# Row fetch by pre-scaled byte offsets, with more edge pairs moved from the gather queue to the SP and ACT DMA queues

A Trainium2 kernel in raw Bass, reviewed for correctness before it was run.

## The reference

~~~python
import numpy as np
import jax
import jax.numpy as jnp
def _softmax(x, axis=-1):
    return jax.nn.softmax(x, axis=axis)
def _gelu(x):
    return jax.nn.gelu(x, approximate=True)
def _silu(x):
    return jax.nn.silu(x)
def _sigmoid(x):
    return jax.nn.sigmoid(x)
def _layernorm(x, axis=-1, eps=1e-05):
    m = jnp.mean(x, axis=axis, keepdims=True)
    v = jnp.var(x, axis=axis, keepdims=True)
    return (x - m) / jnp.sqrt(v + eps)
def _scatter_add(tgt, idx, src, axis=0):
    return tgt.at[idx].add(src)
def _segment_sum(src, seg, n):
    return jax.ops.segment_sum(src, seg, n)
kernel_name = 'mk_gnn_resnorm_d1_gnn_r8_62d724'
def setup_inputs(seed: int=0):
    np.random.seed(seed)
    _w = jnp.asarray
    def _rec_inputs():
        import jax
        import jax.numpy as jnp
        _gk = jax.random.key(seed)
        x = -0.0003929 + 0.9999 * jax.random.normal(jax.random.fold_in(_gk, 1), (8192, 256), jnp.float32)
        src = jax.random.randint(jax.random.fold_in(_gk, 2), (131072,), 0, 8192, jnp.int32)
        dst = jax.random.randint(jax.random.fold_in(_gk, 3), (131072,), 0, 8192, jnp.int32)
        _o = jnp.argsort(dst, stable=True)
        src = src[_o]
        dst = dst[_o]
        edge_attr_64 = 8.74812e-05 + 1.00005 * jax.random.normal(jax.random.fold_in(_gk, 12), (131072, 64), jnp.float32)
        return (x, src, dst, edge_attr_64)
    x, src, dst, edge_attr_64 = _rec_inputs()
    def _L0_gnn_setup():
        import math
        import jax, jax.numpy as jnp
        import numpy as np
        N, C, E, ED, B, H = (8192, 256, 131072, 64, 256, 4)
        NPG = N // B
        BN_EPS = 1e-05
        def _bn(h, gamma, beta):
            return h * (gamma / jnp.sqrt(1.0 + BN_EPS)) + beta
        key = jax.random.key(seed)
        ks = jax.random.split(key, 16)
        g = lambda k, shape, fan: (jax.random.normal(k, shape) / np.sqrt(fan)).astype(jnp.float32)
        x = jax.random.normal(ks[0], (N, C), dtype=jnp.float32)
        edge_index = jax.random.randint(ks[1], (2, E), 0, N)
        edge_attr = jax.random.normal(ks[2], (E, ED), dtype=jnp.float32)
        batch = jnp.repeat(jnp.arange(B), NPG)
        return {'x': x, 'edge_attr': edge_attr, 'w_e': g(ks[3], (ED, C), ED), 'b_e': jnp.zeros((C,), jnp.float32), 'w1': g(ks[4], (C, C), C), 'b1': jnp.zeros((C,), jnp.float32), 'w2': g(ks[5], (C, C), C), 'b2': jnp.zeros((C,), jnp.float32), 'bn1_g': jnp.ones((C,), jnp.float32), 'bn1_b': jnp.zeros((C,), jnp.float32), 'in_w': g(ks[6], (3 * C, C), C), 'in_b': jnp.zeros((3 * C,), jnp.float32), 'out_w': g(ks[7], (C, C), C), 'out_b': jnp.zeros((C,), jnp.float32), 'bn2_g': jnp.ones((C,), jnp.float32), 'bn2_b': jnp.zeros((C,), jnp.float32), 'm_w1': g(ks[8], (C, 2 * C), C), 'm_b1': jnp.zeros((2 * C,), jnp.float32), 'm_w2': g(ks[9], (2 * C, C), 2 * C), 'm_b2': jnp.zeros((C,), jnp.float32), 'bn3_g': jnp.ones((C,), jnp.float32), 'bn3_b': jnp.zeros((C,), jnp.float32), 'edge_index': edge_index, 'batch': batch}
    _L0_gnn_all = _L0_gnn_setup()
    _L0_gnn_in = {k: v for k, v in _L0_gnn_all.items() if k in ('w_e', 'b_e', 'w1', 'b1', 'w2', 'b2', 'bn1_g', 'bn1_b', 'in_w', 'in_b', 'out_w', 'out_b', 'bn2_g', 'bn2_b', 'm_w1', 'm_b1', 'm_w2', 'm_b2', 'bn3_g', 'bn3_b')}
    del _L0_gnn_all
    return {'x': x, 'src': src, 'dst': dst, 'edge_attr_64': edge_attr_64, 'L0_gnn_w_e': _L0_gnn_in['w_e'], 'L0_gnn_b_e': _L0_gnn_in['b_e'], 'L0_gnn_w1': _L0_gnn_in['w1'], 'L0_gnn_b1': _L0_gnn_in['b1'], 'L0_gnn_w2': _L0_gnn_in['w2'], 'L0_gnn_b2': _L0_gnn_in['b2'], 'L0_gnn_bn1_g': _L0_gnn_in['bn1_g'], 'L0_gnn_bn1_b': _L0_gnn_in['bn1_b'], 'L0_gnn_in_w': _L0_gnn_in['in_w'], 'L0_gnn_in_b': _L0_gnn_in['in_b'], 'L0_gnn_out_w': _L0_gnn_in['out_w'], 'L0_gnn_out_b': _L0_gnn_in['out_b'], 'L0_gnn_bn2_g': _L0_gnn_in['bn2_g'], 'L0_gnn_bn2_b': _L0_gnn_in['bn2_b'], 'L0_gnn_m_w1': _L0_gnn_in['m_w1'], 'L0_gnn_m_b1': _L0_gnn_in['m_b1'], 'L0_gnn_m_w2': _L0_gnn_in['m_w2'], 'L0_gnn_m_b2': _L0_gnn_in['m_b2'], 'L0_gnn_bn3_g': _L0_gnn_in['bn3_g'], 'L0_gnn_bn3_b': _L0_gnn_in['bn3_b']}
def reference(x, src, dst, edge_attr_64, L0_gnn_w_e, L0_gnn_b_e, L0_gnn_w1, L0_gnn_b1, L0_gnn_w2, L0_gnn_b2, L0_gnn_bn1_g, L0_gnn_bn1_b, L0_gnn_in_w, L0_gnn_in_b, L0_gnn_out_w, L0_gnn_out_b, L0_gnn_bn2_g, L0_gnn_bn2_b, L0_gnn_m_w1, L0_gnn_m_b1, L0_gnn_m_w2, L0_gnn_m_b2, L0_gnn_bn3_g, L0_gnn_bn3_b):
    import jax
    import jax.numpy as jnp
    def _L0_gnn_ref(x, edge_attr, w_e, b_e, w1, b1, w2, b2, bn1_g, bn1_b, in_w, in_b, out_w, out_b, bn2_g, bn2_b, m_w1, m_b1, m_w2, m_b2, bn3_g, bn3_b, edge_index, batch):
        import math
        import jax, jax.numpy as jnp
        import numpy as np
        N, C, E, ED, B, H = (8192, 256, 131072, 64, 256, 4)
        NPG = N // B
        BN_EPS = 1e-05
        def _bn(h, gamma, beta):
            return h * (gamma / jnp.sqrt(1.0 + BN_EPS)) + beta
        src, dst = (edge_index[0], edge_index[1])
        ea = edge_attr @ w_e + b_e
        msg = jax.nn.relu(x[src] + ea)
        agg = jax.ops.segment_sum(msg, dst, num_segments=N)
        t = x + agg
        h_local = jax.nn.relu(t @ w1 + b1) @ w2 + b2
        h_local = _bn(h_local + x, bn1_g, bn1_b)
        hd = x.reshape(B, NPG, C)
        qkv = hd @ in_w.T + in_b
        q, k, v = jnp.split(qkv, 3, axis=-1)
        dh = C // H
        rs = lambda a: a.reshape(B, NPG, H, dh).transpose(0, 2, 1, 3)
        q, k, v = (rs(q), rs(k), rs(v))
        scores = jnp.einsum('bhqd,bhkd->bhqk', q, k) / np.sqrt(dh)
        attn = jax.nn.softmax(scores, axis=-1)
        o = jnp.einsum('bhqk,bhkd->bhqd', attn, v).transpose(0, 2, 1, 3).reshape(B, NPG, C)
        h_attn = (o @ out_w.T + out_b).reshape(N, C)
        h_attn = _bn(h_attn + x, bn2_g, bn2_b)
        out = h_local + h_attn
        out = out + (jax.nn.relu(out @ m_w1 + m_b1) @ m_w2 + m_b2)
        return _bn(out, bn3_g, bn3_b)
    edge_index = jnp.stack([src, dst])
    batch0 = jnp.zeros((8192,), jnp.int32)
    x = _layernorm(x + _L0_gnn_ref(x, edge_attr_64, L0_gnn_w_e, L0_gnn_b_e, L0_gnn_w1, L0_gnn_b1, L0_gnn_w2, L0_gnn_b2, L0_gnn_bn1_g, L0_gnn_bn1_b, L0_gnn_in_w, L0_gnn_in_b, L0_gnn_out_w, L0_gnn_out_b, L0_gnn_bn2_g, L0_gnn_bn2_b, L0_gnn_m_w1, L0_gnn_m_b1, L0_gnn_m_w2, L0_gnn_m_b2, L0_gnn_bn3_g, L0_gnn_bn3_b, edge_index, batch0), axis=-1)
    return x
_drawn_inputs = setup_inputs
def setup_inputs(seed=0):
    import zlib
    import numpy as np
    out = dict(_drawn_inputs(seed))
    spreads = {'L0_gnn_b_e': (0.0, 0.1),
     'L0_gnn_b1': (0.0, 0.724),
     'L0_gnn_b2': (0.0, 0.568),
     'L0_gnn_bn1_g': (1.0, 0.2),
     'L0_gnn_bn1_b': (0.0, 0.624),
     'L0_gnn_in_b': (0.0, 0.464),
     'L0_gnn_out_b': (0.0, 0.577),
     'L0_gnn_bn2_g': (1.0, 0.554),
     'L0_gnn_bn2_b': (0.0, 0.637),
     'L0_gnn_m_b1': (0.0, 0.8),
     'L0_gnn_m_b2': (0.0, 0.697),
     'L0_gnn_bn3_g': (1.0, 0.2),
     'L0_gnn_bn3_b': (0.0, 0.8)}
    factors = {}
    for name, (base, spread) in spreads.items():
        noise = np.random.default_rng([zlib.crc32(name.encode()), seed]).standard_normal(out[name].shape)
        drawn = base * np.exp(spread * noise) if base else spread * noise
        out[name] = jnp.asarray(drawn.astype(out[name].dtype))
    for name, factor in factors.items():
        out[name] = (out[name] * factor).astype(out[name].dtype)
    return out
~~~

## The kernel before

This version passed the check below.

Parts that the change does not touch are left out, as marked.

~~~python
from contextlib import ExitStack
import concourse.bass as bass
from concourse import mybir
fp32 = mybir.dt.float32
i32 = mybir.dt.int32
ALU = mybir.AluOpType
ACT = mybir.ActivationFunctionType
AX = mybir.AxisListType
N, C, E, ED = 8192, 256, 131072, 64
H, NPG = 4, 32
DH = C // H
CC = C // 128
P = 128
TG = 8
GE = TG * P
NG = E // GE
PG = TG // 2
NP = NG * PG
IT = 32
GI = NG // IT
TI = GI * PG // 2
ND = NP // 2
NB = N // IT
NX = 7
NM = 8
NEA = 3
AHEAD = 3
SLACK = 1
BN_SCALE = 1.0 / (1.0 + 1e-5) ** 0.5
LN_EPS = 1e-5
PER = N // NG
SUB = 4
TS = TG // SUB
W = P // SUB
GW = 2 * NPG
FULL = 512
NJ = N // FULL
RB = FULL // P
V_INB, V_B1, V_B2, V_G1, V_A1, V_OB, V_G2, V_A2, V_MB1, V_MB2, V_G3, V_A3 = (
    0, 6, 8, 10, 12, 14, 16, 18, 20, 24, 26, 28)
NV = 30
NXT, NOT = 3, 2
ROWS, LOADED = 2 * P, 16
SP_ROWS, SP_TURNS, SP_LEAD = 8, 242, 9
ACT_ROWS, ACT_CYCLE, ACT_LEAD = 3, 83, 6
SCALE_TURN, FOLD_TURN, BIAS_TURN = 9, 11, 12
HEADS = {"q": (0, 1), "k": (2, 3), "sc": (4, 6), "soft": (5, 7), "v": (8, 9), "av": (11, 13)}
HEADS_EARLY = {"q": (0, 1), "k": (2, 3), "sc": (4, 5), "soft": (5, 6), "v": (7, 8), "av": (9, 10)}
def heads_base(J):
    return max(16 * J - 12, 12 * J)
BLOCKS = [(FULL * J, FULL) for J in range(12)] + [
    (6144 + 256 * n, 256) for n in range(6)] + [(7680 + 128 * n, 128) for n in range(4)]
NODES = {"w1": (0, 1), "B": (3, 5), "z": (4, 6), "m1": (7, 8, 9, 10), "m2": (11, 13),
         "T": (14, 15), "log": (15, 16), "y": (16, 17), "xn": (8, 9), "out": (17, 18)}
NODES_256 = {"w1": (0,), "B": (1,), "z": (2,), "m1": (2, 3), "m2": (4,), "T": (5,), "log": (6,),
             "y": (7,), "xn": (2,), "out": (8,)}
FIRST_256 = {12: 211, 13: 217, 14: 223, 15: 229, 16: 235, 17: 243}
NODES_128 = {
    18: {"w1": (247,), "B": (248,), "z": (249,), "m1": (249,), "m2": (250,), "T": (251,),
         "log": (252,), "y": (253,), "xn": (247,), "out": (254,)},
    19: {"w1": (250,), "B": (251,), "z": (252,), "m1": (252,), "m2": (253,), "T": (254,),
         "log": (255,), "y": (256,), "xn": (), "out": (257,)},
    20: {"w1": (254,), "B": (255,), "z": (256,), "m1": (256,), "m2": (257,), "T": (258,),
         "log": (259,), "y": (260,), "xn": (252,), "out": (261,)},
    21: {"w1": (256,), "B": (257,), "z": (258,), "m1": (258,), "m2": (259,), "T": (260,),
         "log": (260,), "y": (261,), "xn": (), "out": (262,)},
}
LASTB = 21
SUMS = {2 * n + 1: n for n in range(NG)}
TURNS = 264
CHUNKS = {"w1": CC, "B": CC, "m1": 2 * CC, "m2": CC}
def sp_turn(i):
    return 1 + i * SP_TURNS // (SP_ROWS * ROWS)
def act_turn(i):
    return 3 + i // ROWS * ACT_CYCLE + i % ROWS * (ACT_CYCLE - ACT_LEAD - 1) // ROWS
FETCHED = [2 * (sp_turn(ROWS * (n + 1) - 1) + SP_LEAD) + 1 for n in range(SP_ROWS)]
FETCHED += [2 * (act_turn(ROWS * (n + 1) - 1) + ACT_LEAD) for n in range(ACT_ROWS)]
GATHERED = [q for q in range(NP) if q not in FETCHED]
def uses(b, stage):
# ... lines 80 to 113 left out
def gnn_layer(nc, t, out):
    k = Kept()
    k.t, k.out = t, out
    k.sum_dram = nc.dram_tensor("sum_dram", (N, C), fp32, kind="Internal").ap()
    k.oT_dram = nc.dram_tensor("oT_dram", (IT, P, CC, NB), fp32, kind="Internal").ap()
    with ExitStack() as ctx:
        def sb(name, shape, dt=fp32):
            return ctx.enter_context(nc.sbuf_tensor(name, shape, dt))
        k.bank = [ctx.enter_context(nc.psum_tensor(f"bank{n}", [P, 512], fp32)) for n in range(8)]
# ... lines 123 to 141 left out
        k.xg = sb("xg", [P, NX, 2 * C])
        k.rows = sb("rows", [P, 3, 2 * C])
        k.of_rows = sb("of_rows", [P, -(-len(FETCHED) * ROWS // (P * LOADED)) * LOADED], i32)
        k.ea = sb("ea", [P, NEA, 4 * P])
        k.msg = sb("msg", [P, NM, 2 * C])
# ... lines 147 to 159 left out
        k.xn = sb("xn", [P, 2, 2, C])
        k.y = k.xn
        k.dst_g = k.h2[:, 0:2, :].rearrange("p c n -> p (c n)").bitcast(i32)
        k.dst_p = k.oT[:, 0, :, :].rearrange("p c (g t) -> p (c g) t", t=TG).bitcast(i32)
        k.gammas = k.xn[:, :, :, :].rearrange("p a b c -> p (a b) c")[:, 0:3, :]
        k.stats, k.mv = sb("stats", [P, 2, 2, 6]), sb("mv", [P, 2, 2, 2])
        k.logv, k.root = sb("logv", [P, 2, 2]), sb("root", [P, 2, 2])
        k.rstd, k.fix = sb("rstd", [P, 2]), sb("fix", [P, 2])
        program(nc, k)
def program(nc, k):
    t, EA, G, KB = k.t, k.EA, k.G, k.KB
    aggT, ident, vecT, s12 = k.aggT, k.ident, k.vecT, k.s12
    xg, ea, msg, onehot = k.xg, k.ea, k.msg, k.onehot
    with ExitStack() as ctx:
        def sem(name):
            return ctx.enter_context(nc.semaphore(name))
        s_src, s_src2, s_dstg, s_dstp = (sem(f"s_{n}_loaded") for n in (
            "src", "src_rest", "dst_groups", "dst_tiles"))
        s_we, s_vec, s_in, s_ow, s_w1, s_w2, s_m1, s_m2, s_gam = (
            sem(f"s_{n}_loaded") for n in ("we", "vectors", "in_w", "out_w", "w1", "w2",
                                           "m1", "m2", "gammas"))
        s_ber, s_kbd = sem("s_be_rows_loaded"), sem("s_kbd_cleared")
        s_ident, s_set, s_own = sem("s_ident"), sem("s_banks_set"), sem("s_setup_chain")
        s_base, s_baseT = sem("s_base_made"), sem("s_base_spread")
        s_scaled, s_fold, s_c0, s_mc = (sem(n) for n in ("s_weights_scaled", "s_v_bias_folded",
                                                         "s_c0_made", "s_m1_c0"))
        s_bias, s_spread = sem("s_biases_made"), sem("s_base_copied")
        s_of_rows = sem("s_of_rows_loaded")
        s_row = [[sem(f"s_rows_{n}_{two}") for two in range(2)] for n in range(len(FETCHED))]
        s_ea = [sem(f"s_edge_attr_{n}") for n in range(NEA)]
        s_xg = [sem(f"s_gathered_{n}") for n in range(NX)]
        s_seed, s_prod, s_msg = (sem(n) for n in ("s_x_seeded", "s_ea_product", "s_msg_made"))
        s_seg, s_agg, s_aggT, s_added = (sem(n) for n in (
            "s_group_summed", "s_agg_copied", "s_agg_transposed", "s_agg_added"))
        s_oh, s_part = sem("s_onehot_made"), sem("s_window_added")
        s_pre = [sem(f"s_agg_preloaded_{n}") for n in range(2)]
        s_xT = [sem(f"s_xT_loaded_{n}") for n in range(NXT)]
        s_qk, s_qkc, s_v, s_vc = (sem(n) for n in ("s_q_k", "s_q_k_copied", "s_v", "s_v_copied"))
        s_sc, s_dif, s_exp, s_prob, s_soft = (sem(n) for n in (
            "s_scores", "s_scores_shifted", "s_exp", "s_probs", "s_softmax_chain"))
        s_av, s_oc = sem("s_attention_out"), sem("s_attention_out_copied")
        s_ost = [sem(f"s_oT_stored_{n}") for n in range(NOT)]
        s_p1, s_h1, s_p2, s_o, s_z = (sem(n) for n in ("s_w1_product", "s_h1", "s_w2_product",
                                                       "s_out_made", "s_z"))
        s_p3, s_h2, s_p4, s_yT, s_t = (sem(n) for n in (
            "s_m1_product", "s_h2", "s_m2_product", "s_yT", "s_y_transposed"))
        s_xn = [sem(f"s_x_rows_{n}") for n in range(2)]
        s_r, s_st, s_mv, s_log, s_root, s_rs, s_y = (sem(n) for n in (
            "s_row", "s_stats", "s_variance", "s_log_variance", "s_root", "s_rstd_chain", "s_y"))
        s_out = [sem(f"s_out_stored_{n}") for n in range(2)]
        s_go = sem("s_general_go")
        g = General(sem)
        block = ctx.enter_context(nc.Block())
        x_blocks = t["x"].rearrange("(i b p) c -> i p b c", b=2, p=P)
        def cols(b):
            w = BLOCKS[b][1]
            at = 0 if w == FULL else b % 2 * 256
            return slice(at, at + w)
        def part(b):
            n0, w = BLOCKS[b]
            return n0 // FULL, slice(n0 % FULL, n0 % FULL + w)
        def rows(b, use):
            n0, w = BLOCKS[b]
            first = n0 % 256 // P
            return n0 // 256 + use, slice(first, first + min(w, 256) // P)
        def bank(b, stage):
            if b == LASTB:
                return EA[("w1", "B", "m1", "m2", "T").index(stage) % 4]
            return k.XA if b in (18, 20) else k.XN
        def row_buffer(n):
            return n % 2 if n < SP_ROWS else 2
        def load_rows(n, i, engine):
            at = (n % (P * LOADED // ROWS)) * (ROWS // LOADED) + i // LOADED
            col = n // (P * LOADED // ROWS) * LOADED
            _, of = nc.values_load_multi_w_load_instructions(
                k.of_rows[at:at + 1, col:col + LOADED], engines=(engine,), min_val=0, max_val=N - 1,
                skip_runtime_bounds_check_because="src holds numbers of rows of x")
            return of
        @block.sync
        def _(sp):
            of_row = [()]
            def fetch_row(n, i):
                if n == 0 and i == 0:
                    sp.wait_ge(s_of_rows, 16)
                if n >= 2 and i == 0:
                    sp.wait_ge(s_seed, FETCHED[n - 2] + 1)
                if i % LOADED == 0:
                    of_row[0] = load_rows(n, i, mybir.EngineType.SP)
                two, e = i // P, i % P
                sp.dma_start(k.rows[e:e + 1, row_buffer(n), two * C:(two + 1) * C],
                             t["x"][bass.ds(of_row[0][i % LOADED], 1), :]
                             ).then_inc(s_row[n][two], 16)
            def load_ea(n):
                if n >= NEA:
                    sp.wait_ge(s_prod, 2 * (n - NEA) + 2)
                sp.dma_start(ea[:, n % NEA, :], t["ea"][n, :, :]).then_inc(s_ea[n % NEA], 16)
            def load_xT(J):
                if J >= NXT:
                    last = covering((J - NXT) * FULL, (J - NXT + 1) * FULL)
                    sp.wait_ge(s_o, before(last + 1, "B"))
                for two in range(2):
                    sp.dma_start(k.xT[:, J % NXT, :, two * NB:(two + 1) * NB],
                                 t["xT"][2 * J + two, :, :, :]).then_inc(s_xT[J % NXT], 16)
            def preload(i):
                if i >= 2:
                    sp.wait_ge(s_pre[i % 2], 16 * (i // 2))
                sp.dma_start(aggT[:, :, i * NB:(i + 1) * NB],
                             t["xT"][i, :, :, :]).then_inc(s_pre[i % 2], 16)
            sp.dma_start(k.srcs[:, 0:8 * TG], t["srcs"][:, 0:8 * TG]).then_inc(s_src, 16)
            sp.dma_start(k.dst_g[:, :], t["dst_g"]).then_inc(s_dstg, 16)
            load_ea(0)
            sp.dma_start(k.of_rows[:, :], t["of_rows"]).then_inc(s_of_rows, 16)
            sp.dma_start(k.dst_p[:, :, :], t["dst_p"]).then_inc(s_dstp, 16)
            sp.dma_start(k.srcs[:, 8 * TG:], t["srcs"][:, 8 * TG:]).then_inc(s_src2, 16)
            load_ea(1)
            load_xT(0)
            for i in range(AHEAD):
                preload(i)
            for turn in range(TURNS):
# ... lines 279 to 292 left out
                for b, stage, use in nodes_in(turn, ("out", "xn")):
                    unit, sub = rows(b, use)
                    if stage == "out":
                        row = BLOCKS[b][0] + use * 256
# ... lines 297 to 300 left out
                    else:
# ... lines 302 to 305 left out
                        sp.dma_start(k.xn[:, unit % 2, :, :], x_blocks[unit, :, :, :]
                                     ).then_inc(s_xn[unit % 2], 16)
                for row in range(SP_ROWS * ROWS):
                    if sp_turn(row) == turn:
                        fetch_row(row // ROWS, row % ROWS)
            def stored():
                for n in range(2):
                    sp.wait_ge(s_out[n], 16 * stores_before(IT + n))
                for n in range(NOT):
                    sp.wait_ge(s_ost[n], 16 * (IT // NOT))
            with sp.If(sp.value_load(k.bad_i[0:1, 0:1], min_val=0, max_val=1) > 0):
                stored()
                sp.sem_inc(s_go, 1)
# ... lines 319 to 321 left out
        def _(pool):
# ... lines 323 to 331 left out
            for slot, q in enumerate(GATHERED):
# ... lines 333 to 337 left out
                    pool.wait_ge(s_seed, GATHERED[slot - NX + 1] + 1)
                for n in range(2):
                    at = 2 * q + n
                    pool.indirect_dma_start(
                        xg[:, slot % NX, n * C:(n + 1) * C], None,
                        t["x"],
                        bass.IndirectOffsetOnAxis(k.srcs[:, at:at + 1], 0)
                    ).then_inc(s_xg[slot % NX], 16)
            with pool.If(pool.value_load(k.bad_i[0:1, 0:1], min_val=0, max_val=1) > 0):
                pool.wait_ge(s_go, 1)
                general_pool(nc, k, g, pool)
        @block.scalar
        def _(act):
            nc.scalar.preload_act_table_set("natural_log_exp_and_others")
            act.dma_start(k.be_rows[:, :], t["be_rows"]).then_inc(s_ber, 16)
            act.dma_start(k.we[:, :], t["we"]).then_inc(s_we, 16)
            act.dma_start(vecT[:, :], t["vec"]).then_inc(s_vec, 16)
            act.dma_start(k.iwT[:, :, :], t["in_w"]).then_inc(s_in, 16)
            act.dma_start(k.gammas[:, :, :], t["gammas"]).then_inc(s_gam, 16)
            act.dma_start(k.owT[:, :, :], t["out_w"]).then_inc(s_ow, 16)
            act.dma_start(k.w1[:, :, :], t["w1"]).then_inc(s_w1, 16)
            act.dma_start(k.w2[:, :, :], t["w2"]).then_inc(s_w2, 16)
            act.dma_start(k.m1[:, :, :], t["m1"]).then_inc(s_m1, 16)
            act.dma_start(k.m2[:, :, :], t["m2"]).then_inc(s_m2, 16)
            of_row = [()]
            def fetch_row(n, i):
                if n == SP_ROWS and i == 0:
                    act.wait_ge(s_of_rows, 16)
                if n > SP_ROWS and i == 0:
                    act.wait_ge(s_seed, FETCHED[n - 1] + 1)
                if i % LOADED == 0:
                    of_row[0] = load_rows(n, i, mybir.EngineType.Activation)
                two, e = i // P, i % P
                act.dma_start(k.rows[e:e + 1, row_buffer(n), two * C:(two + 1) * C],
                              t["x"][bass.ds(of_row[0][i % LOADED], 1), :]
                              ).then_inc(s_row[n][two], 16)
            def message(q):
                act.wait_ge(s_prod, q // 2 + 1)
                nc.scalar.activation(msg[:, q % NM, :], EA[q % 4][:, :], ACT.Relu
                                     ).then_inc(s_msg, 1)
            def copy_agg(n):
                act.wait_ge(s_seg, n + 1)
                nc.scalar.copy(k.agg[:, :], G[:, 0:C]).then_inc(s_agg, 1)
            def attention(J, stage, n):
                X = k.XA
                if stage == "q":
                    if J == 0 and n == 0:
                        act.wait_ge(s_vec, 16)
                    act.wait_ge(s_qk, 4 * J + n + 1)
                    nc.scalar.activation(k.qT[:, n, :], X[:, :], ACT.Identity,
                                         bias=vecT[:, V_INB + n:V_INB + n + 1]).then_inc(s_qkc, 1)
                if stage == "k":
                    if J == 0 and n == 0:
                        act.wait_ge(s_kbd, 1)
                    act.wait_ge(s_qk, 4 * J + 2 + n + 1)
                    for h in range(2):
                        of = slice(h * DH, (h + 1) * DH)
                        ins = nc.scalar.activation(
                            k.kbd[of, n, :, h, :], X[of, :].rearrange("p (r n) -> p r n", n=GW),
                            ACT.Identity, bias=vecT[of, V_INB + 2 + n:V_INB + 3 + n])
                    ins.then_inc(s_qkc, 1)
                if stage == "soft":
# ... lines 400 to 413 left out
            def node(b, stage, use):
# ... lines 415 to 435 left out
                if stage == "log":
                    v = before(b, "T") + use
                    _, sub = rows(b, use)
                    act.wait_ge(s_mv, v + 1)
                    nc.scalar.activation(k.logv[:, v % 2, sub], k.mv[:, v % 2, sub, 1], ACT.Ln,
# ... lines 441 to 444 left out
            for turn in range(TURNS):
# ... lines 446 to 452 left out
                if turn in SUMS:
                    copy_agg(SUMS[turn])
                for row in range(ACT_ROWS * ROWS):
                    if act_turn(row) == turn:
                        fetch_row(SP_ROWS + row // ROWS, row % ROWS)
            with act.If(act.value_load(k.bad_i[0:1, 0:1], min_val=0, max_val=1) > 0):
                act.wait_ge(s_go, 1)
                general_scalar(nc, k, g, act)
        @block.vector
        def _(dve):
            made, soft = [0], [0]
            def step_of(ins):
                ins.then_inc(s_own, 1)
                made[0] += 1
            def settle():
                dve.wait_ge(s_own, made[0])
            def soft_of(ins):
                ins.then_inc(s_soft, 1)
                soft[0] += 1
            lo, hi, base, bad, span, off = (k.lohi[:, n, :] for n in range(6))
            even = k.even[:, 0:1].to_broadcast([P, SUB])
            X = k.XN
            dve.wait_ge(s_ident, 4)
            nc.vector.tensor_copy(KB[:, C:C + W], k.iota[:, :])
            nc.vector.memset(k.eps[:, :], LN_EPS)
            dve.wait_ge(s_ber, 16)
            step_of(nc.vector.tensor_copy(KB[:, 0:C], k.be_rows[:, :]))
            dve.wait_ge(s_dstg, 16)
            by_sub = k.dst_g[:, :].rearrange("p (s e) -> p s e", s=SUB)
            nc.vector.tensor_reduce(hi, by_sub, AX.X, ALU.max)
            step_of(nc.vector.tensor_reduce(lo, by_sub, AX.X, ALU.min))
            settle()
            step_of(nc.vector.tensor_scalar(base, lo, float(N - W), None, ALU.min))
            settle()
            nc.vector.tensor_tensor(span, hi, base, ALU.subtract)
            nc.vector.tensor_tensor(bad, lo, even, ALU.subtract)
            step_of(nc.vector.tensor_tensor(off, base, even, ALU.subtract))
            settle()
            nc.vector.tensor_scalar(span, span, float(W - 1), None, ALU.is_gt)
            nc.vector.tensor_scalar(bad, bad, float(-PER * SLACK), None, ALU.is_lt)
            step_of(nc.vector.tensor_scalar(off, off, float(AHEAD * NB - (GI - 1) * PER - W), None,
                                            ALU.is_gt))
            settle()
            step_of(nc.vector.tensor_reduce(
                k.bad[:, :], k.lohi[:, 3:6, :].rearrange("p a s -> p (a s)"), AX.X, ALU.max))
            settle()
            nc.vector.tensor_copy(lo, k.bad[:, 0:1].to_broadcast([P, SUB])).then_inc(s_base, 1)
            dve.wait_ge(s_baseT, 1)
            dve.wait_ge(s_dstp, 16)
            for sub in range(SUB):
                tiles = slice(sub * TS, (sub + 1) * TS)
                ins = nc.vector.tensor_tensor(
                    k.rel[:, :, tiles], k.dst_p[:, :, tiles],
                    X[:, sub * P:(sub + 1) * P].unsqueeze(2).to_broadcast([P, NG, TS]),
                    ALU.subtract)
# ... lines 508 to 513 left out
            def weights(turn):
                if turn == SCALE_TURN:
# ... lines 516 to 519 left out
                    for n, (w, blocks) in enumerate(((k.w2, CC), (k.owT, CC), (k.m2, 4))):
                        ins = nc.vector.scalar_tensor_tensor(
                            w[:, :, :], w[:, :, :], BN_SCALE,
                            k.gammas[:, n:n + 1, :].to_broadcast([P, blocks, C]),
                            ALU.mult, ALU.mult)
                    ins.then_inc(s_scaled, 1)
                    dve.wait_ge(s_vec, 16)
                    for n, v in enumerate((V_G1, V_G2, V_G3)):
                        ins = nc.vector.tensor_scalar(s12[:, 2 * n:2 * n + 2], vecT[:, v:v + 2],
                                                      BN_SCALE, None, ALU.mult)
                    step_of(ins)
                if turn == FOLD_TURN:
                    settle()
                    nc.vector.tensor_tensor(s12[:, 6:8], s12[:, 0:2], s12[:, 2:4], ALU.add)
                    nc.vector.tensor_tensor(k.c0[:, :], s12[:, 0:2], vecT[:, V_B2:V_B2 + 2],
                                            ALU.mult)
                    nc.vector.tensor_tensor(k.fold[:, :], s12[:, 2:4], vecT[:, V_OB:V_OB + 2],
                                            ALU.mult)
                    step_of(nc.vector.tensor_tensor(k.c3[:, :], vecT[:, V_A1:V_A1 + 2],
                                                    vecT[:, V_A2:V_A2 + 2], ALU.add))
# ... lines 540 to 550 left out
                    settle()
                    step_of(nc.vector.tensor_tensor(k.c3[:, :], k.c3[:, :], s12[:, 4:6], ALU.mult))
                    settle()
                    nc.vector.tensor_tensor(k.c3[:, :], k.c3[:, :], vecT[:, V_A3:V_A3 + 2],
# ... lines 555 to 559 left out
            def seed(q):
                if q in FETCHED:
                    n = FETCHED.index(q)
                    pair = k.rows[:, row_buffer(n), :]
                    for two in range(2):
                        dve.wait_ge(s_row[n][two], 16 * P)
                else:
                    slot = GATHERED.index(q)
# ... lines 568 to 586 left out
            def add_agg(n):
                _, at = nc.values_load_multi_w_load_instructions(
                    k.base_i[0:1, n, :], engines=(mybir.EngineType.DVE,), min_val=0, max_val=N - W,
                    skip_runtime_bounds_check_because="the minimum with N - W bounds each start")
                dve.wait_ge(s_aggT, n + 1)
# ... lines 592 to 600 left out
                for sub in range(SUB):
                    if sub:
                        dve.wait_ge(s_part, (SUB - 1) * n + sub)
                    window = aggT[:, :, bass.ds(at[sub], W)]
                    nc.vector.tensor_tensor(window, sums[:, :, sub * W:(sub + 1) * W], window,
                                            ALU.add
                                            ).then_inc(s_added if sub == SUB - 1 else s_part, 1)
            def attention(J, stage, n):
# ... lines 609 to 624 left out
                if stage == "soft":
# ... lines 626 to 631 left out
                    soft_of(nc.vector.tensor_tensor(
                        prob, prob, k.rs[:, :].unsqueeze(2).to_broadcast([P, 2 * H, NPG]),
                        ALU.mult))
                    dve.wait_ge(s_soft, soft[0])
                    for g in quarter:
# ... lines 637 to 640 left out
            def node(b, stage, use):
                at = cols(b)
                J, of_slab = part(b)
                if stage == "B":
                    dve.wait_ge(s_p2, before(b, "B") + use + 1)
                    for c, of in chunks(b, "B", use):
                        ins = nc.vector.scalar_tensor_tensor(
                            k.o[:, c, at], k.xT[:, J % NXT, c, of_slab], s12[:, 6 + c:7 + c],
                            bank(b, "B")[:, of], ALU.mult, ALU.add)
                    ins.then_inc(s_o, 1)
                if stage == "m2":
# ... lines 652 to 658 left out
                if stage not in ("T", "y"):
                    return
                unit, sub = rows(b, use)
                v, count = before(b, "T") + use, sub.stop - sub.start
                row = k.y[:, unit % 2, sub, :]
# ... lines 664 to 677 left out
                if stage == "y":
                    root, fix, rstd = k.root[:, v % 2, sub], k.fix[:, sub], k.rstd[:, sub]
                    dve.wait_ge(s_root, v + 1)
                    nc.vector.scalar_tensor_tensor(fix, root, -0.5, root, ALU.mult, ALU.mult
                                                   ).then_inc(s_rs, 1)
                    dve.wait_ge(s_rs, 3 * v + 1)
                    nc.vector.scalar_tensor_tensor(fix, mv[:, :, 1], LN_EPS, fix, ALU.add, ALU.mult
                                                   ).then_inc(s_rs, 1)
                    dve.wait_ge(s_rs, 3 * v + 2)
                    nc.vector.scalar_tensor_tensor(rstd, fix, 1.5, root, ALU.add, ALU.mult
                                                   ).then_inc(s_rs, 1)
                    dve.wait_ge(s_rs, 3 * v + 3)
                    for n in range(count):
                        m = sub.start + n
                        ins = nc.vector.tensor_scalar(row[:, n, :], row[:, n, :], mv[:, n, 0:1],
                                                      k.rstd[:, m:m + 1], ALU.subtract, ALU.mult)
                    ins.then_inc(s_y, 1)
            seed(0)
            seed(1)
            make_onehot(0)
            for turn in range(TURNS):
# ... lines 699 to 714 left out
                for b, stage, use in nodes_in(turn, ("B", "m2", "T", "y")):
                    node(b, stage, use)
            with dve.If(dve.value_load(k.bad_i[0:1, 0:1], min_val=0, max_val=1) > 0):
                dve.wait_ge(s_go, 1)
                general_vector(nc, k, g, dve)
        @block.tensor
        def _(pe):
# ... lines 722 to 727 left out
            X = k.XN
# ... lines 729 to 742 left out
            def products(d):
# ... lines 744 to 746 left out
                pe.wait_ge(s_seed, 2 * d + 2)
                for two in range(2):
                    for pair in range(2):
                        rows = slice(pair * ED, (pair + 1) * ED)
                        at = (2 * h + two) * P
                        ins = nc.tensor.matmul(EA[(2 * d + pair) % 4][:, two * C:(two + 1) * C],
                                               ea[rows, n % NEA, at:at + P], k.we[rows, :],
                                               start=False, stop=True,
                                               skip_group_check=True)
                ins.then_inc(s_prod, 1)
            def sum_group(n):
# ... lines 758 to 761 left out
                for tile in range(TS):
                    for sub in range(SUB):
                        at = sub * TS + tile
                        q, two = PG * n + at // 2, at % 2
                        ins = nc.tensor.matmul(G[sub * W:(sub + 1) * W, 0:C],
                                               onehot[:, n % 2, at, :],
                                               msg[:, q % NM, two * C:(two + 1) * C],
                                               start=tile == 0, stop=tile == TS - 1)
                ins.then_inc(s_seg, 1)
# ... lines 771 to 794 left out
            def attention(J, stage, n):
# ... lines 796 to 808 left out
                if stage == "sc":
# ... lines 810 to 813 left out
                    for r in range(2):
                        for c in range(CC):
                            for m in range(2):
                                two = 4 * n + 2 * r + m
                                col = r * C + c * P
                                ins = nc.tensor.matmul(
                                    XA[m * GW:(m + 1) * GW, col:col + P],
                                    k.qT[:, c, two * GW:(two + 1) * GW],
                                    k.kbd[:, c, two, :, :].rearrange("p h n -> p (h n)"),
                                    start=True, stop=True)
                    ins.then_inc(s_sc, 1)
# ... lines 825 to 835 left out
                if stage == "av":
# ... lines 837 to 841 left out
                    for b in range(2):
                        for h in range(H):
                            at, col = DH * (h % 2), h // 2 * NB + b * P
                            ins = nc.tensor.matmul(XA[at:at + DH, col:col + P],
                                                   k.vn[:, 2 * n + b, h * DH:(h + 1) * DH],
                                                   k.probT[:, n, b * H + h, :],
# ... lines 848 to 920 left out
            for turn in range(TURNS):
# ... lines 922 to 930 left out
                if turn in SUMS:
                    sum_group(SUMS[turn])
            with pe.If(pe.value_load(k.bad_i[0:1, 0:1], min_val=0, max_val=1) > 0):
                pe.wait_ge(s_go, 1)
                general_tensor(nc, k, g, pe)
class General:
    TILES, BLOCKS = E // P, N // P
    def __init__(self, sem):
        self.init, self.load, self.x, self.rows, self.store = (sem(n) for n in (
            "s_init", "s_tile_loaded", "s_x_rows_g", "s_sum_rows", "s_rows_stored"))
        self.below, self.we, self.dst, self.T, self.featT, self.prod = (sem(n) for n in (
# ... lines 942 to 953 left out
    def buffers(k):
        b = Kept()
        rows = k.xg
        b.rows_x, b.rows_s, b.msg = rows[:, 0, 0:C], rows[:, 0, C:2 * C], rows[:, 1, 0:C]
        b.block_rows, b.we = rows[:, 1, C:2 * C], rows[:, 2, 0:C]
        b.same, b.same_low = rows[:, 2, C:C + P], rows[:, 2, C + P:C + 2 * P]
        b.below, b.feat, b.featT = rows[:, 3, 0:P], rows[:, 3, P:P + ED], rows[:, 3, 2 * P:3 * P]
        b.dst_f, b.to_f, b.earlier = (rows[:, 4, n:n + 1] for n in range(3))
        b.src_i, b.dst_i, b.to_i = (k.dst_g[:, n:n + 1] for n in range(3))
        return b
def general_sync(nc, k, g, sp):
# ... lines 965 to 972 left out
    with sp.Fori(0, g.TILES) as n:
        sp.wait_ge(g.free, n + 1)
        for to, of in ((b.src_i, t["src"]), (b.dst_i, t["dst"])):
            sp.dma_start(to, of[bass.ds(n * P, P)].rearrange("(p a) -> p a", a=1)
                         ).then_inc(g.load, 16)
        sp.dma_start(b.feat, t["edge_attr"][bass.ds(n * P, P), :]).then_inc(g.load, 16)
    sp.wait_ge(g.store, 16 * g.TILES)
    with sp.Fori(0, g.BLOCKS) as n:
        sp.wait_ge(g.placed, n + 1)
        sp.dma_start(b.block_rows, k.sum_dram[bass.ds(n * P, P), :]).then_inc(g.block, 16)
    x_blocks = t["x"].rearrange("(i b p) c -> i p b c", b=2, p=P)
    out_blocks = k.out.rearrange("(i b p) c -> i p b c", b=2, p=P)
    with sp.Fori(0, IT) as j:
        sp.wait_ge(g.out, 16 * j + 16)
        sp.dma_start(k.xT[:, 0, :, 0:NB], t["xT"][bass.ds(j, 1), :, :, :].rearrange(
            "a p c n -> (a p) c n")).then_inc(g.nl, 16)
        sp.dma_start(k.oT[:, 0, :, 0:NB], k.oT_dram[bass.ds(j, 1), :, :, :].rearrange(
            "a p c n -> (a p) c n")).then_inc(g.nl, 16)
        sp.dma_start(k.xn[:, 0, :, :], x_blocks[bass.ds(j, 1), :, :, :].rearrange(
            "a p b c -> (a p) b c")).then_inc(g.nl, 16)
        sp.wait_ge(g.y, j + 1)
# ... lines 994 to 996 left out
def general_pool(nc, k, g, pool):
# ... lines 998 to 1004 left out
    with pool.Fori(0, g.TILES) as n:
        pool.wait_ge(g.load, 48 * n + 48)
        pool.sem_inc(g.turn, 1)
        pool.indirect_dma_start(b.rows_x, None, t["x"],
                                bass.IndirectOffsetOnAxis(b.src_i, 0)).then_inc(g.x, 16)
        pool.indirect_dma_start(b.rows_s, None, k.sum_dram[:, :],
                                bass.IndirectOffsetOnAxis(b.dst_i, 0)).then_inc(g.rows, 16)
        pool.wait_ge(g.new, n + 1)
        pool.sem_inc(g.turn, 1)
# ... lines 1014 to 1044 left out
def general_vector(nc, k, g, dve):
# ... lines 1046 to 1050 left out
    with dve.Fori(0, g.TILES) as n:
# ... lines 1052 to 1058 left out
        dve.wait_ge(g.chain, 4 * n + 1)
        nc.vector.tensor_tensor(b.same_low, b.same, b.below, ALU.mult).then_inc(g.chain, 1)
        dve.wait_ge(g.chain, 4 * n + 2)
        nc.vector.tensor_reduce(b.earlier, b.same_low, AX.X, ALU.max).then_inc(g.chain, 1)
# ... lines 1063 to 1070 left out
        dve.wait_ge(g.msg, 2 * n + 1)
        nc.vector.tensor_scalar(b.msg, b.msg, 0.0, None, ALU.max).then_inc(g.msg, 1)
        dve.wait_ge(g.sum, n + 1)
        dve.wait_ge(g.rows, 16 * n + 16)
        nc.vector.tensor_tensor(b.rows_s, bank[3][:, 0:C], b.rows_s, ALU.add).then_inc(g.new, 1)
    dve.sem_inc(g.placed, 1)
# ... lines 1077 to 1082 left out
    with dve.Fori(0, IT) as j:
# ... lines 1084 to 1106 left out
        nc.vector.scalar_tensor_tensor(k.fix[:, :], k.root[:, 0, :], -0.5, k.root[:, 0, :], ALU.mult,
                                       ALU.mult).then_inc(g.norm, 1)
        dve.wait_ge(g.norm, 6 * j + 4)
        nc.vector.scalar_tensor_tensor(k.fix[:, :], var, LN_EPS, k.fix[:, :], ALU.add, ALU.mult
                                       ).then_inc(g.norm, 1)
        dve.wait_ge(g.norm, 6 * j + 5)
        nc.vector.scalar_tensor_tensor(k.rstd[:, :], k.fix[:, :], 1.5, k.root[:, 0, :], ALU.add,
                                       ALU.mult).then_inc(g.norm, 1)
        dve.wait_ge(g.norm, 6 * j + 6)
        for n in range(2):
# ... lines 1117 to 1179 left out
def kernel(**inputs):
# ... lines 1181 to 1211 left out
    for name, a in laid.items():
        a = np.ascontiguousarray(a)
        arrays[f"in_{name}_dram"] = a
        t[name] = nc.dram_tensor(f"in_{name}_dram", a.shape, _mybir.dt.from_np(a.dtype),
                                 kind="ExternalInput").ap()
    out = nc.dram_tensor("out_0_dram", (N, C), fp32, kind="ExternalOutput").ap()
# ... lines 1218 to 1221 left out
~~~

## The change

The kernel fetches rows of `x` for most edge pairs by indirect DMA from GpSimd, and for a few "fetched" pairs by single-row DMAs from SP and ACT. The change makes each single-row DMA cheaper to issue: VectorE multiplies the row numbers by the row size once, in `k.of_rows`. SP and ACT then use the loaded register directly as a byte offset into a uint8 view of `x`. The sequencer time saved pays for more fetched pairs: nine on SP instead of eight, and five on ACT instead of three, with the ACT cycle shortened from 83 to 50 turns.

~~~diff
--- before.py
+++ after.py
@@ -2,8 +2,9 @@
 import concourse.bass as bass
 from concourse import mybir
 fp32 = mybir.dt.float32
 i32 = mybir.dt.int32
+u8 = mybir.dt.uint8
 ALU = mybir.AluOpType
 ACT = mybir.ActivationFunctionType
 AX = mybir.AxisListType
 N, C, E, ED = 8192, 256, 131072, 64
@@ -40,10 +41,10 @@
     0, 6, 8, 10, 12, 14, 16, 18, 20, 24, 26, 28)
 NV = 30
 NXT, NOT = 3, 2
 ROWS, LOADED = 2 * P, 16
-SP_ROWS, SP_TURNS, SP_LEAD = 8, 242, 9
-ACT_ROWS, ACT_CYCLE, ACT_LEAD = 3, 83, 6
+SP_ROWS, SP_TURNS, SP_LEAD = 9, 242, 9
+ACT_ROWS, ACT_CYCLE, ACT_LEAD = 5, 50, 6
 SCALE_TURN, FOLD_TURN, BIAS_TURN = 9, 11, 12
 HEADS = {"q": (0, 1), "k": (2, 3), "sc": (4, 6), "soft": (5, 7), "v": (8, 9), "av": (11, 13)}
 HEADS_EARLY = {"q": (0, 1), "k": (2, 3), "sc": (4, 5), "soft": (5, 6), "v": (7, 8), "av": (9, 10)}
 def heads_base(J):
@@ -183,9 +184,9 @@
         s_base, s_baseT = sem("s_base_made"), sem("s_base_spread")
         s_scaled, s_fold, s_c0, s_mc = (sem(n) for n in ("s_weights_scaled", "s_v_bias_folded",
                                                          "s_c0_made", "s_m1_c0"))
         s_bias, s_spread = sem("s_biases_made"), sem("s_base_copied")
-        s_of_rows = sem("s_of_rows_loaded")
+        s_of_rows, s_row_at = sem("s_of_rows_loaded"), sem("s_row_addresses")
         s_row = [[sem(f"s_rows_{n}_{two}") for two in range(2)] for n in range(len(FETCHED))]
         s_ea = [sem(f"s_edge_attr_{n}") for n in range(NEA)]
         s_xg = [sem(f"s_gathered_{n}") for n in range(NX)]
         s_seed, s_prod, s_msg = (sem(n) for n in ("s_x_seeded", "s_ea_product", "s_msg_made"))
@@ -225,30 +226,33 @@
         def bank(b, stage):
             if b == LASTB:
                 return EA[("w1", "B", "m1", "m2", "T").index(stage) % 4]
             return k.XA if b in (18, 20) else k.XN
+        x_bytes = t["x"].rearrange("(a n) c -> a (n c)", a=1).bitcast(u8)
+        row_bytes = k.rows[:, :, :].bitcast(u8)
         def row_buffer(n):
             return n % 2 if n < SP_ROWS else 2
         def load_rows(n, i, engine):
             at = (n % (P * LOADED // ROWS)) * (ROWS // LOADED) + i // LOADED
             col = n // (P * LOADED // ROWS) * LOADED
             _, of = nc.values_load_multi_w_load_instructions(
-                k.of_rows[at:at + 1, col:col + LOADED], engines=(engine,), min_val=0, max_val=N - 1,
+                k.of_rows[at:at + 1, col:col + LOADED], engines=(engine,), min_val=0,
+                max_val=(N - 1) * 4 * C,
                 skip_runtime_bounds_check_because="src holds numbers of rows of x")
             return of
         @block.sync
         def _(sp):
             of_row = [()]
             def fetch_row(n, i):
                 if n == 0 and i == 0:
-                    sp.wait_ge(s_of_rows, 16)
+                    sp.wait_ge(s_row_at, 1)
                 if n >= 2 and i == 0:
                     sp.wait_ge(s_seed, FETCHED[n - 2] + 1)
                 if i % LOADED == 0:
                     of_row[0] = load_rows(n, i, mybir.EngineType.SP)
                 two, e = i // P, i % P
-                sp.dma_start(k.rows[e:e + 1, row_buffer(n), two * C:(two + 1) * C],
-                             t["x"][bass.ds(of_row[0][i % LOADED], 1), :]
+                sp.dma_start(row_bytes[e:e + 1, row_buffer(n), two * 4 * C:(two + 1) * 4 * C],
+                             x_bytes[0:1, bass.ds(of_row[0][i % LOADED], 4 * C)]
                              ).then_inc(s_row[n][two], 16)
             def load_ea(n):
                 if n >= NEA:
                     sp.wait_ge(s_prod, 2 * (n - NEA) + 2)
@@ -361,16 +365,16 @@
             act.dma_start(k.m2[:, :, :], t["m2"]).then_inc(s_m2, 16)
             of_row = [()]
             def fetch_row(n, i):
                 if n == SP_ROWS and i == 0:
-                    act.wait_ge(s_of_rows, 16)
+                    act.wait_ge(s_row_at, 1)
                 if n > SP_ROWS and i == 0:
                     act.wait_ge(s_seed, FETCHED[n - 1] + 1)
                 if i % LOADED == 0:
                     of_row[0] = load_rows(n, i, mybir.EngineType.Activation)
                 two, e = i // P, i % P
-                act.dma_start(k.rows[e:e + 1, row_buffer(n), two * C:(two + 1) * C],
-                              t["x"][bass.ds(of_row[0][i % LOADED], 1), :]
+                act.dma_start(row_bytes[e:e + 1, row_buffer(n), two * 4 * C:(two + 1) * 4 * C],
+                              x_bytes[0:1, bass.ds(of_row[0][i % LOADED], 4 * C)]
                               ).then_inc(s_row[n][two], 16)
             def message(q):
                 act.wait_ge(s_prod, q // 2 + 1)
                 nc.scalar.activation(msg[:, q % NM, :], EA[q % 4][:, :], ACT.Relu
@@ -476,8 +480,11 @@
             nc.vector.tensor_copy(KB[:, C:C + W], k.iota[:, :])
             nc.vector.memset(k.eps[:, :], LN_EPS)
             dve.wait_ge(s_ber, 16)
             step_of(nc.vector.tensor_copy(KB[:, 0:C], k.be_rows[:, :]))
+            dve.wait_ge(s_of_rows, 16)
+            nc.vector.tensor_scalar(k.of_rows[:, :], k.of_rows[:, :], float(4 * C), None, ALU.mult
+                                    ).then_inc(s_row_at, 1)
             dve.wait_ge(s_dstg, 16)
             by_sub = k.dst_g[:, :].rearrange("p (s e) -> p s e", s=SUB)
             nc.vector.tensor_reduce(hi, by_sub, AX.X, ALU.max)
             step_of(nc.vector.tensor_reduce(lo, by_sub, AX.X, ALU.min))
~~~

## The check

The check is the build for the chip, then a run in the instruction-level simulator with its race detector on. The run must end, and the outputs must be finite and agree with the reference within bounds. The ways it can end:

A. it passes
B. a data race: two accesses to the same memory (SBUF, PSUM or DRAM) that nothing orders, a PSUM bank conflict among them
C. a semaphore race: a wait that different increments can meet, or an increment or clear that is not ordered with a wait and can change what the wait sees
D. deadlock or hang: instructions wait on each other for ever, whether the build finds the cycle, the simulator stops, or the run times out
E. NaN or inf turns up in an output or on the way
F. wrong values: finite, but they differ from the reference by more than the check allows
G. a read of memory that was never written or still holds another tile's data, or an access out of bounds
H. the build refuses the kernel: no space, an operand or instruction that the hardware rules do not allow, or a check of the builder such as low-precision accumulation
I. the chip stops the program with an error

## The review, before the run

**Row table, `k.of_rows`.** The SP DMA writes it and increments `s_of_rows`. VectorE waits `dve.wait_ge(s_of_rows, 16)`, scales it in place and increments `s_row_at` once. SP (at `n == 0 and i == 0`) and ACT (at `n == SP_ROWS and i == 0`) each wait `s_row_at >= 1` before their first register load. No shown reader is left on the old semaphore, and one increment meets two waits for 1.

**Setup cycle.** Before the scaling, VectorE needs `s_ident` and `s_ber`, and `be_rows` is the first DMA that ACT issues. SP issues `of_rows` fourth, after `load_ea(0)`, which has no wait. Nothing in that chain depends on a fetched row, so there is no cycle.

**Numerics of the scaling.** VectorE computes in fp32, and the largest product is 8191 * 1024 = 8387584. That is below 2^24, and the factor is a power of two, so the result is exact. Input and output are the same elements, so the in-place write does not shift data.

**Bounds.** `x_bytes` has 8192 * 1024 = 8388608 bytes. The largest offset plus 4 * C is 8387584 + 1024 = 8388608, which fits exactly and matches the new `max_val`. The destination slice is `two * 1024` to `two * 1024 + 1024` of a 2048-byte row, the same bytes as before. Both sides are uint8 of shape [1, 1024], so the HWDGE queue is not asked to cast.

**Table size.** The columns are ceil(14 * 256 / 2048) * 16 = 32, as with 11 pairs. For n = 13, `load_rows` gives rows from 80 on and column 16, inside the table. The host layout is not shown and must follow `FETCHED`. The old second column block already held n = 8 to 10, so that indexing was exercised.

**Schedule.** SP pairs are 73, 127, 181, 235, 289, 343, 397, 451 and 503. ACT pairs are 102, 202, 302, 402 and 502. All are distinct and below NP = 512. Pairs 502 and 503 now fall in the same product, but each has its own buffer and semaphores. The last fetch turns are 242 on SP and 245 on ACT, inside TURNS.

**Row buffers.**
- SP alternates buffers 0 and 1. Pair index 8 takes buffer 0 after index 6, guarded by `s_seed >= FETCHED[6] + 1` = 398. It starts at turn 216, when pair 397 (nominal turn 198) is long past.
- ACT keeps buffer 2. Its next pair starts at turn 53 + 50n and waits for the pair of nominal turn 51 + 50n. In the old schedule these were 86 + 83n and 84 + 83n, so the gap of two turns is unchanged.
- ACT finishes issuing at turn 45 + 50n, six turns before use, also as before.

**Semaphore counts.** Each `s_row[n][two]` receives 128 increments of 16, and `seed` waits for `16 * P` = 2048. The list is sized by `len(FETCHED)`. Seven semaphores are added; about 115 are visible outside `General`.

**Gather queue.** `GATHERED` shrinks from 501 to 498 entries, and slots are numbered by position in that list. The wait `GATHERED[slot - NX + 1]` is also by position. Fetched pairs of both parities existed before, so hidden code cannot rely on parity of q. Pair 32, where the second part of `srcs` begins, is still gathered.

**Least trusted place.** The views `t["x"].rearrange(...).bitcast(u8)` and `k.rows[:, :, :].bitcast(u8)` deserve the least trust. Earlier bitcasts keep four bytes per element, while these must multiply the last dimension by four. Both have a contiguous last dimension, so the view is well defined. A builder that refuses a width change would stop here. If only the dtype changed, without the shape, the slices would fall outside the view, which also shows at build. A second, smaller doubt is the unseen host code for `of_rows`.

Chances: A 85%, B 3%, C 1%, D 2%, E 0.5%, F 2%, G 1.5%, H 4.5%, I 0.5%.

Forecast: A.

## The result

The version passed the check. It also gave the right result on a Trainium2 chip.

## An earlier try

An earlier version of this change produced NaN or inf:

~~~text
NonfiniteError: rows has 150 nan elements, 0.2288818359375%
~~~

From that version to this one:

~~~diff
--- before.py
+++ after.py
@@ -36,20 +36,20 @@
 GW = 2 * NPG
 FULL = 512
 NJ = N // FULL
 RB = FULL // P
 V_INB, V_B1, V_B2, V_G1, V_A1, V_OB, V_G2, V_A2, V_MB1, V_MB2, V_G3, V_A3 = (
     0, 6, 8, 10, 12, 14, 16, 18, 20, 24, 26, 28)
 NV = 30
 NXT, NOT = 3, 2
 ROWS, LOADED = 2 * P, 16
-SP_ROWS, SP_TURNS, SP_LEAD = 8, 242, 9
-ACT_ROWS, ACT_CYCLE, ACT_LEAD = 3, 83, 6
+SP_ROWS, SP_TURNS, SP_LEAD = 9, 242, 9
+ACT_ROWS, ACT_CYCLE, ACT_LEAD = 5, 50, 6
 SCALE_TURN, FOLD_TURN, BIAS_TURN = 9, 11, 12
 HEADS = {"q": (0, 1), "k": (2, 3), "sc": (4, 6), "soft": (5, 7), "v": (8, 9), "av": (11, 13)}
 HEADS_EARLY = {"q": (0, 1), "k": (2, 3), "sc": (4, 5), "soft": (5, 6), "v": (7, 8), "av": (9, 10)}
 def heads_base(J):
     return max(16 * J - 12, 12 * J)
 BLOCKS = [(FULL * J, FULL) for J in range(12)] + [
     (6144 + 256 * n, 256) for n in range(6)] + [(7680 + 128 * n, 128) for n in range(4)]
 NODES = {"w1": (0, 1), "B": (3, 5), "z": (4, 6), "m1": (7, 8, 9, 10), "m2": (11, 13),
          "T": (14, 15), "log": (15, 16), "y": (16, 17), "xn": (8, 9), "out": (17, 18)}
@@ -179,19 +179,19 @@
         s_we, s_vec, s_in, s_ow, s_w1, s_w2, s_m1, s_m2, s_gam = (
             sem(f"s_{n}_loaded") for n in ("we", "vectors", "in_w", "out_w", "w1", "w2",
                                            "m1", "m2", "gammas"))
         s_ber, s_kbd = sem("s_be_rows_loaded"), sem("s_kbd_cleared")
         s_ident, s_set, s_own = sem("s_ident"), sem("s_banks_set"), sem("s_setup_chain")
         s_base, s_baseT = sem("s_base_made"), sem("s_base_spread")
         s_scaled, s_fold, s_c0, s_mc = (sem(n) for n in ("s_weights_scaled", "s_v_bias_folded",
                                                          "s_c0_made", "s_m1_c0"))
         s_bias, s_spread = sem("s_biases_made"), sem("s_base_copied")
-        s_of_rows = sem("s_of_rows_loaded")
+        s_of_rows, s_row_at = sem("s_of_rows_loaded"), sem("s_row_addresses")
         s_row = [[sem(f"s_rows_{n}_{two}") for two in range(2)] for n in range(len(FETCHED))]
         s_ea = [sem(f"s_edge_attr_{n}") for n in range(NEA)]
         s_xg = [sem(f"s_gathered_{n}") for n in range(NX)]
         s_seed, s_prod, s_msg = (sem(n) for n in ("s_x_seeded", "s_ea_product", "s_msg_made"))
         s_seg, s_agg, s_aggT, s_added = (sem(n) for n in (
             "s_group_summed", "s_agg_copied", "s_agg_transposed", "s_agg_added"))
         s_oh, s_part = sem("s_onehot_made"), sem("s_window_added")
         s_pre = [sem(f"s_agg_preloaded_{n}") for n in range(2)]
         s_xT = [sem(f"s_xT_loaded_{n}") for n in range(NXT)]
@@ -222,39 +222,41 @@
         def rows(b, use):
             n0, w = BLOCKS[b]
             first = n0 % 256 // P
             return n0 // 256 + use, slice(first, first + min(w, 256) // P)
         def bank(b, stage):
             if b == LASTB:
                 return EA[("w1", "B", "m1", "m2", "T").index(stage) % 4]
             return k.XA if b in (18, 20) else k.XN
         x_bytes = t["x"].rearrange("(a n) c -> a (n c)", a=1).bitcast(u8)
+        row_bytes = k.rows[:, :, :].bitcast(u8)
         def row_buffer(n):
             return n % 2 if n < SP_ROWS else 2
         def load_rows(n, i, engine):
             at = (n % (P * LOADED // ROWS)) * (ROWS // LOADED) + i // LOADED
             col = n // (P * LOADED // ROWS) * LOADED
             _, of = nc.values_load_multi_w_load_instructions(
-                k.of_rows[at:at + 1, col:col + LOADED], engines=(engine,), min_val=0, max_val=N - 1,
+                k.of_rows[at:at + 1, col:col + LOADED], engines=(engine,), min_val=0,
+                max_val=(N - 1) * 4 * C,
                 skip_runtime_bounds_check_because="src holds numbers of rows of x")
             return of
         @block.sync
         def _(sp):
             of_row = [()]
             def fetch_row(n, i):
                 if n == 0 and i == 0:
-                    sp.wait_ge(s_of_rows, 16)
+                    sp.wait_ge(s_row_at, 1)
                 if n >= 2 and i == 0:
                     sp.wait_ge(s_seed, FETCHED[n - 2] + 1)
                 if i % LOADED == 0:
                     of_row[0] = load_rows(n, i, mybir.EngineType.SP)
                 two, e = i // P, i % P
-                sp.dma_start(k.rows[e:e + 1, row_buffer(n), two * C:(two + 1) * C].bitcast(u8),
+                sp.dma_start(row_bytes[e:e + 1, row_buffer(n), two * 4 * C:(two + 1) * 4 * C],
                              x_bytes[0:1, bass.ds(of_row[0][i % LOADED], 4 * C)]
                              ).then_inc(s_row[n][two], 16)
             def load_ea(n):
                 if n >= NEA:
                     sp.wait_ge(s_prod, 2 * (n - NEA) + 2)
                 sp.dma_start(ea[:, n % NEA, :], t["ea"][n, :, :]).then_inc(s_ea[n % NEA], 16)
             def load_xT(J):
                 if J >= NXT:
                     last = covering((J - NXT) * FULL, (J - NXT + 1) * FULL)
@@ -358,25 +360,25 @@
             act.dma_start(k.gammas[:, :, :], t["gammas"]).then_inc(s_gam, 16)
             act.dma_start(k.owT[:, :, :], t["out_w"]).then_inc(s_ow, 16)
             act.dma_start(k.w1[:, :, :], t["w1"]).then_inc(s_w1, 16)
             act.dma_start(k.w2[:, :, :], t["w2"]).then_inc(s_w2, 16)
             act.dma_start(k.m1[:, :, :], t["m1"]).then_inc(s_m1, 16)
             act.dma_start(k.m2[:, :, :], t["m2"]).then_inc(s_m2, 16)
             of_row = [()]
             def fetch_row(n, i):
                 if n == SP_ROWS and i == 0:
-                    act.wait_ge(s_of_rows, 16)
+                    act.wait_ge(s_row_at, 1)
                 if n > SP_ROWS and i == 0:
                     act.wait_ge(s_seed, FETCHED[n - 1] + 1)
                 if i % LOADED == 0:
                     of_row[0] = load_rows(n, i, mybir.EngineType.Activation)
                 two, e = i // P, i % P
-                act.dma_start(k.rows[e:e + 1, row_buffer(n), two * C:(two + 1) * C].bitcast(u8),
+                act.dma_start(row_bytes[e:e + 1, row_buffer(n), two * 4 * C:(two + 1) * 4 * C],
                               x_bytes[0:1, bass.ds(of_row[0][i % LOADED], 4 * C)]
                               ).then_inc(s_row[n][two], 16)
             def message(q):
                 act.wait_ge(s_prod, q // 2 + 1)
                 nc.scalar.activation(msg[:, q % NM, :], EA[q % 4][:, :], ACT.Relu
                                      ).then_inc(s_msg, 1)
             def copy_agg(n):
                 act.wait_ge(s_seg, n + 1)
                 nc.scalar.copy(k.agg[:, :], G[:, 0:C]).then_inc(s_agg, 1)
@@ -473,18 +475,21 @@
                 soft[0] += 1
             lo, hi, base, bad, span, off = (k.lohi[:, n, :] for n in range(6))
             even = k.even[:, 0:1].to_broadcast([P, SUB])
             X = k.XN
             dve.wait_ge(s_ident, 4)
             nc.vector.tensor_copy(KB[:, C:C + W], k.iota[:, :])
             nc.vector.memset(k.eps[:, :], LN_EPS)
             dve.wait_ge(s_ber, 16)
             step_of(nc.vector.tensor_copy(KB[:, 0:C], k.be_rows[:, :]))
+            dve.wait_ge(s_of_rows, 16)
+            nc.vector.tensor_scalar(k.of_rows[:, :], k.of_rows[:, :], float(4 * C), None, ALU.mult
+                                    ).then_inc(s_row_at, 1)
             dve.wait_ge(s_dstg, 16)
             by_sub = k.dst_g[:, :].rearrange("p (s e) -> p s e", s=SUB)
             nc.vector.tensor_reduce(hi, by_sub, AX.X, ALU.max)
             step_of(nc.vector.tensor_reduce(lo, by_sub, AX.X, ALU.min))
             settle()
             step_of(nc.vector.tensor_scalar(base, lo, float(N - W), None, ALU.min))
             settle()
             nc.vector.tensor_tensor(span, hi, base, ALU.subtract)
             nc.vector.tensor_tensor(bad, lo, even, ALU.subtract)
~~~

## Which parts matter

Each of these was run through the same check:

- the change without its part at lines 249 to 365 (from `sp.dma_start(k.rows[e:e + 1, row_buffer(n), two * C:(two + 1) * C],`) of the kernel before: was refused by the build ("IndexError: For AP AP { tensor: Py(0x7ff3283a7e20), offset: Int(0), ap: BoxedI64Pairs([[256, 8192], [1, 256]]), const_val: None, runtime_checks: RuntimeChecks(None), dep_tracking_offset: None }, index DynSlice(start=RuntimeValue(val=RegisterHandles(handles=(RegisterHandle(name="SP_tmp_load_of_rows_67", engine=SP),)), min_val=0, max_val=8387584, guaranteed_mod_val=0, out_of_modulus=1), size=1, step=1), with start_max=8387584, for dimension 0 is out of range [0, 8192). This range may be overly conservative - you can refine it with nc.s_assert_within/ge/le(")
- the change without its part at lines 371 to 480 (from `act.dma_start(k.rows[e:e + 1, row_buffer(n), two * C:(two + 1) * C],`) of the kernel before: was refused by the build ("IndexError: For AP AP { tensor: Py(0x7ff7600c3ec0), offset: Int(0), ap: BoxedI64Pairs([[256, 8192], [1, 256]]), const_val: None, runtime_checks: RuntimeChecks(None), dep_tracking_offset: None }, index DynSlice(start=RuntimeValue(val=RegisterHandles(handles=(RegisterHandle(name="Activation_tmp_load_of_rows_11110", engine=Activation),)), min_val=0, max_val=8387584, guaranteed_mod_val=0, out_of_modulus=1), size=1, step=1), with start_max=8387584, for dimension 0 is out of range [0, 8192). This range may be overly conservative - you can refine it with nc.s_a")

## Why

**Units of the offset.** `k.of_rows` arrives holding row numbers. VectorE turns them into byte offsets with `nc.vector.tensor_scalar(k.of_rows[:, :], k.of_rows[:, :], float(4 * C), None, ALU.mult`, and both fetch engines use them in `x_bytes[0:1, bass.ds(of_row[0][i % LOADED], 4 * C)]`. The largest offset is 8191 * 1024 = 8387584. Its slice ends at 8388608, which is the byte length of `x`. The Trainium skill's VectorE page gives fp32 internal arithmetic, exact for integers below 2^24, so every product is exact.

The other runs show how tightly these lines belong together. The earlier try had the byte view but no scaling and `max_val=N - 1`. It built, because 8191 + 1024 fits easily inside the view, and it ended with `NonfiniteError: rows has 150 nan elements`. With a row number used as a byte offset, a fetch reads 1024 bytes from somewhere in the first nine rows of `x`. Unless the number is a multiple of 4, each float is put together from pieces of two, and some patterns are NaN. 150 elements at 0.2288818359375% means 65536 elements, the size of one [128, 512] pair buffer. Byte-shifted random floats would give NaN in some thousandths of the elements, so the magnitude agrees.

The opposite mismatch, a byte-sized declared maximum against a row view, is refused. With the SP fetch left on `t["x"][bass.ds(of_row[0][i % LOADED], 1), :]`, the build stops with `start_max=8387584` against `[0, 8192)`. The ACT fetch left as it was gives the same error with an Activation register. By its line range the first of these runs also kept ACT's old wait, and the second also left out the scaling, so what the build refused is the declared `max_val`, not the values in the table.

**Order on the row table.** The DMA raises `s_of_rows`, VectorE waits for 16, scales in place and raises `s_row_at`, and SP and ACT wait `s_row_at` >= 1 before their first load. Leaving the old wait on SP would let it load a number before or during the scaling. That slip alone was not run: both left-out runs stopped at the build.

**Row buffers.** There are now 14 fetched pairs. SP alternates buffers 0 and 1 under `sp.wait_ge(s_seed, FETCHED[n - 2] + 1)`. Pair index 8 becomes an SP pair and takes buffer 0 after index 6, waiting for `s_seed` 398. ACT keeps buffer 2 under `act.wait_ge(s_seed, FETCHED[n - 1] + 1)`. `row_buffer` and ACT's first-trip test both use `SP_ROWS`, so the boundary moves in both places at once.

**Completion counts.** Each `s_row[n][two]` collects 128 DMAs of 16, and `seed` waits `dve.wait_ge(s_row[n][two], 16 * P)`, the full 2048. Many DMAs in flight share the semaphore, but only the full total is waited for, so one DMA's increments cannot stand in for another's missing ones. No other pair uses the same semaphore.

**Schedule.** The 14 pair numbers are distinct and below 512. The last fetch turns are 242 on SP and 245 on ACT, inside the 264 turns. A repeated pair number would break the pairing, because `FETCHED.index(q)` finds only the first.

**Not settled.** The earlier try differs from the passing version in the scaling, `max_val`, the form of the SBUF view, the waits and the pair counts together. The missing scaling is enough to explain the NaN, but was not run alone. The new pair counts were not run without the byte offsets either. No timing is printed, so the speed gain is not shown.

## On a chip

A simulator pass does not by itself settle DMA timing between engines or a register-held offset whose runtime bounds check is skipped (`skip_runtime_bounds_check_because`), but this version also gave the right result on a Trainium2 chip. That the full-count wait is the safe one on hardware rests on the Trainium skill's DMA page, under which only the full increment means that all data has landed. No run shown covers other timings of this kernel on the chip.

## The review in hindsight

The forecast of A was right. The step that decided it is the bounds and numerics pair: "The largest offset plus 4 * C is 8387584 + 1024 = 8388608, which fits exactly and matches the new `max_val`", with the exactness of the product below 2^24. The missing scaling is enough to explain the earlier try, and the two left-out runs turn on the declared maximum against the row view; no run shown tests the exactness.

The order on the table was also closed with the right lines: `s_of_rows` to VectorE, then `s_row_at` to both fetch engines. The place it trusted least, the widening bitcast, held: the build accepted the views and the values came out right.

The review checked that the offset stays in bounds and is exact. It did not point out that the bounds check compares the declared maximum and guards only one direction: a byte-sized `max_val` against a row view is refused, while unscaled numbers against a byte view build and run. That was not needed for the forecast, since the scaling line is present.

## What to carry to other kernels

When an index changes its unit, for example from rows to bytes, change its producer, its declared maximum, every view it indexes and every wait on it together. The build-time bounds check on a register offset compares the declared maximum with the view, so it catches an offset declared too large, not one whose declared maximum is wrong, and an offset in too small a unit stays in range and reads wrong bytes. Check that the largest scaled value plus the slice does not pass the end of the view (for the last row it ends exactly there), and, if VectorE does the scaling, that it stays below 2^24, or that the factor is a power of two and the unscaled numbers stay below 2^24.
